# A change to a kernel

A Trainium2 kernel in raw Bass. Each change is traced through the code before it is run; then its result is given, and at the end why.

## The inputs

From the reference program:

~~~python
kernel_name = 'mk_macaron_d1_jaxref_r8_f1ea65'
~~~

The reference program's inputs, by name, type and shape:

~~~text
L0_attn_x: float32 [16, 512, 128]
L0_attn_w_q: float32 [128, 1024]
L0_attn_w_k: float32 [128, 1024]
L0_attn_w_v: float32 [128, 1024]
L0_attn_w_proj: float32 [1024, 128]
L0_attn_b_proj: float32 [128]
L0_attn_ln_gamma: float32 [128]
L0_attn_ln_beta: float32 [128]
L0_ffn_w_gate: float32 [352, 128]
L0_ffn_w_up: float32 [352, 128]
L0_ffn_w_down: float32 [128, 352]
~~~

## The kernel

This version passes the check below. Parts that the changes do not touch are left out, as marked.

~~~python
from contextlib import ExitStack
import concourse.bass as bass
from concourse import mybir
F32 = mybir.dt.float32
F32R = mybir.dt.float32r
I32 = mybir.dt.int32
ALU = mybir.AluOpType
ACT = mybir.ActivationFunctionType
AX = mybir.AxisListType
B, S, D = 16, 512, 128
NH, HD = 16, 64
PAIRS = NH // 2
NP = B * PAIRS
FF = 352
T = S // 128
BLK = 16
XB = D // BLK
HB = FF // BLK
FP = 384
FT = FP // 128
EXP_BITS = 0x40800000
ALPHA = 0.75 * 2.0 ** 22
BETA = 1.5 * 2.0 ** 22
# ... lines 24 to 28 left out
    def sb(self, name, shape, dt=F32):
        return self.ctx.enter_context(self.nc.sbuf_tensor(name, shape, dt))
    def ps(self, name, shape):
        return self.ctx.enter_context(self.nc.psum_tensor(name, shape, F32))
    def sem(self, name):
        return self.ctx.enter_context(self.nc.semaphore(name))
# ... lines 35 to 38 left out
class QuantSems:
    def __init__(self, mem, name):
# ... lines 41 to 44 left out
        self.exps = mem.sem(f"{name}_exps")
        self.magic = mem.sem(f"{name}_magic")
        self.added = mem.sem(f"{name}_added")
        self.grid = mem.sem(f"{name}_grid")
        self.quant = mem.sem(f"{name}_quant")
def make_program(nc, x_in, w_q, w_k, w_v, w_proj, b_proj, gamma_in, beta_in, w_gate, w_up, w_down, out):
    v, a, g, pe_ = nc.vector, nc.scalar, nc.gpsimd, nc.tensor
    x_g = x_in.rearrange("b (t p) d -> b p t d", p=128)
    out_g = out.rearrange("b (t p) d -> b p t d", p=128)
    with ExitStack() as whole:
        mem = Mem(nc, whole)
        ident = mem.sb("ident", [128, 128])
        neg_half = mem.sb("neg_half", [128, T])
        gamma = mem.sb("gamma", [128, D])
        beta = mem.sb("beta", [128, D])
# ... lines 60 to 67 stand in the diff
        s_const = mem.sem("s_const")
        s_wraw = mem.sem("s_wraw")
        def ffn_block(last):
            tag = "L" if last else "F"
            EPS2 = 1e-6 if last else 1e-5
            with ExitStack() as scope:
                m = Mem(nc, scope)
                two = range(2)
                xin = [m.sb(f"{tag}xin{i}", [128, T * D]) for i in two]
                xn = [m.sb(f"{tag}xn{i}", [128, T * D]) for i in two]
# ... lines 78 to 83 left out
                scale = [m.sb(f"{tag}scale{i}", [128, T * HB]) for i in two]
# ... lines 85 to 93 left out
                xout = [m.sb(f"{tag}xout{i}", [128, T * D]) for i in two]
# ... lines 95 to 191 left out
                def apply_norm(eng, srs, c, dst, src, i):
                    eng.wait_ge(srs, c + 1)
                    for t in range(T):
                        ins = v.tensor_scalar(dst[:, t * D:(t + 1) * D], src[:, t * D:(t + 1) * D],
                                              mean[i][:, t:t + 1], rstd[i][:, t:t + 1], ALU.subtract, ALU.mult)
                    return ins
                with nc.Block() as block:
                    @block.sync
                    def _(sp):
                        if not last:
                            wraw = h[1][:, 0:NW].rearrange("p (k f) -> p k f", k=3)
                            sp.wait_ge(s_pad, 1)
                            for k, w in enumerate((w_gate, w_up)):
                                sp.dma_start(wraw[:, k, 0:256].rearrange("p (t d) -> p t d", t=2),
                                             w[0:256, :].rearrange("(t p) d -> p t d", p=128)).then_inc(s_wraw, 16)
                                sp.dma_start(wraw[0:FF - 256, k, 256:384], w[256:FF, :]).then_inc(s_wraw, 16)
                            sp.dma_start(wraw[:, 2, 0:FF], w_down).then_inc(s_wraw, 16)
                            for i in two:
                                sp.dma_start(xin[i][:, :].rearrange("p (t d) -> p t d", t=T), x_g[i]).then_inc(s_x[i], 16)
# ... lines 211 to 231 stand in the diff
                            n = NW // BLK
                            src = h[1][:, 0:NW]
                            dve.wait_ge(s_wraw, 80)
                            quant_vector_a(dve, hs, n, 0, src, 1)
                            quant_vector_b(dve, hs, n, 0, 1)
                            quant_vector_c(dve, hs, n, 0, 1)
                            quant_vector_d(dve, hs, n, 0, 1)
# ... lines 239 to 245 stand in the diff
                                    norm_vector(dve, Y[:, bass.ds(2 * j + i, 1), :].rearrange("p o n -> p (o n)"), s_st2, s_mv2, 0, i)
                                for part in (aggr_vector, aggr_vector2, aggr_vector3, aggr_vector4):
                                    for i in two:
                                        part(dve, s_st2, s_mv2, s_ve2, 2 * j + i, EPS2, i)
                                for i in two:
                                    apply_norm(dve, s_rstd2, 2 * j + i, xn[i],
                                               Y[:, bass.ds(2 * j + i, 1), :].rearrange("p o n -> p (o n)"), i).then_inc(s_ln2, 1)
                                for i in two:
                                    dve.wait_ge(s_ln2, 2 * j + i + 1)
                                    v.tensor_tensor(xn[i][:, :].rearrange("p (t d) -> p t d", t=T),
                                                    xn[i][:, :].rearrange("p (t d) -> p t d", t=T),
                                                    gamma[:, :].rearrange("p (o d) -> p o d", o=1).broadcast_to([128, T, D]),
                                                    ALU.mult).then_inc(s_sc, 1)
                                for i in two:
                                    dve.wait_ge(s_sc, 6 * j + i + 1)
                                    v.tensor_tensor(xn[i][:, :].rearrange("p (t d) -> p t d", t=T),
                                                    xn[i][:, :].rearrange("p (t d) -> p t d", t=T),
                                                    beta[:, :].rearrange("p (o d) -> p o d", o=1).broadcast_to([128, T, D]),
# ... lines 264 to 272 stand in the diff
                                else:
                                    dve.wait_ge(s_x[i], 16 * (j + 1))
                                norm_vector(dve, xin[i], s_st, s_mv, 2 * j + i, i)
# ... lines 276 to 278 left out
                            for i in two:
                                if not last and not first:
                                    dve.wait_ge(s_hT_ps, 2 * j + i - 1)
                                    dve.wait_ge(s_y, 2 * j + i - 1)
                                apply_norm(dve, s_rstd, 2 * j + i, xn[i], xin[i], i).then_inc(s_xn, 1)
# ... lines 284 to 297 left out
                            for i in two:
                                for t in range(T):
                                    dve.wait_ge(s_silu, 8 * j + 4 * i + t + 1)
                                    v.tensor_tensor(h[i][:, t * FF:(t + 1) * FF], sg[i][:, t % 2, :],
                                                    pGU[:, t % 2, 1, 0:FF], ALU.mult).then_inc(s_h, 1)
# ... lines 303 to 313 left out
                            for i in two:
                                quant_vector_e(dve, hs, n, c + i, i)
                            for i in two:
# ... lines 317 to 323 stand in the diff
                            if not last:
# ... lines 325 to 331 stand in the diff
                                for i in two:
                                    apply_norm(dve, s_rstd2, 2 * j + i, xn[i], xout[i], i).then_inc(s_ln2, 1)
                        body(0, True)
                        with dve.Fori(1, B // 2) as j:
                            body(j, False)
                    @block.gpsimd
                    def _(pool):
                        if not last:
                            g.memset(h[1][:, :], 0.0).then_inc(s_pad, 1)
                            g.memset(ident[:, :], 0.0).then_inc(s_ident, 1)
                            g.memset(neg_half[:, :], -0.5).then_inc(s_ident, 1)
                            pool.wait_ge(s_ident, 2)
                            g.affine_select(out=ident[:, :], in_=ident[:, :], compare_op=ALU.not_equal, fill=1.0,
                                            base=0, pattern=[[-1, 128]], channel_multiplier=1).then_inc(s_ident, 1)
                        if not last:
# ... lines 347 to 353 stand in the diff
                        with pool.Fori(0, B // 2) as j:
                            if last:
                                for i in two:
# ... lines 357 to 411 left out
                    def _(pe):
# ... lines 413 to 424 left out
                        def body(j, first):
                            for i in two:
                                pe.wait_ge(xs.quant, 2 * j + i + 1)
                                if not first and not last:
                                    pe.wait_ge(s_hT, 2 * j + i - 1)
                                for t in range(T):
                                    ins = tr(pT[i][:, t * 128:(t + 1) * 128], hqT[i][:, 0, t * 128:(t + 1) * 128])
                                ins.then_inc(s_xqT_ps, 1)
                            for i in two:
                                pe.wait_ge(s_xqT, 2 * j + i + 1)
                                for t in range(T):
                                    if not (first and i == 0 and t < 2):
                                        pe.wait_ge(s_h, 8 * j + 4 * i + t - 1)
                                    for k in range(2):
                                        ins = pe_.matmul(pGU[:, t % 2, k, 0:FF], xqT[i][:, t * 128:(t + 1) * 128],
                                                         wguT[:, k, 0:FF], start=True, stop=True)
                                    ins.then_inc(s_gu, 1)
                            for i in two:
                                pe.wait_ge(hs.quant, 2 * j + W0 + i + 1)
                                for t in range(T):
                                    if not (first and i == 0 and t < 2):
                                        pe.wait_ge(s_hqT, 8 * j + 4 * i + t - 1)
                                    for c in range(FT):
                                        ins = tr(pH[t % 2][:, c * 128:(c + 1) * 128], q[i][:, t, c * 128:(c + 1) * 128])
                                    ins.then_inc(s_hqT_ps, 1)
                            for i in two:
                                for t in range(T):
                                    pe.wait_ge(s_hqT, 8 * j + 4 * i + t + 1)
                                    for c in range(FT):
                                        ins = pe_.matmul(pT[i][:, t * 128:(t + 1) * 128], hqT[i][:, c, t * 128:(t + 1) * 128],
                                                         wdT[:, c, :], start=c == 0, stop=c == FT - 1)
                                ins.then_inc(s_down, 1)
                            if not last:
                                for i in two:
                                    pe.wait_ge(s_ln2, 2 * j + i + 1)
                                    pe.wait_ge(s_res, 2 * j + i + 1)
                                    for t in range(T):
                                        ins = tr(pT[i][:, t * 128:(t + 1) * 128], xn[i][:, t * 128:(t + 1) * 128])
                                    ins.then_inc(s_hT_ps, 1)
                        body(0, True)
# ... lines 465 to 479 stand in the diff
        if not isinstance(count, int) or count > 0:
            eng.wait_ge(sem, count)
    def steps(eng, body):
        for j in range(LOOP.start):
# ... lines 484 to 518 stand in the diff
        s_xc = m.sem("s_xc")
        s_q = m.sem("s_q")
        s_k = m.sem("s_k")
# ... lines 522 to 684 stand in the diff
                def split_product(out, w, x):
# ... lines 686 to 777 stand in the diff
def kernel(**inputs):
    import numpy as _np
# ... lines 780 to 792 left out
~~~

## The check

Each version is built for the chip and then run in the instruction-level simulator with its race detector on. The run must end, and the outputs must be finite and agree with the reference within bounds. A version can fail by a data race, a semaphore race, a deadlock, NaN or inf, wrong values, a read of memory that it has not written, or a refusal by the build. The simulator fills memory that was never written with NaN and refuses most reads of bytes that still belong to an earlier tile.

## Change 1, to the kernel above

~~~diff
--- before.py
+++ after.py
@@ -60,8 +60,7 @@
         bproj = mem.sb("bproj", [128, D])
         wguT = mem.sb("wguT", [128, 2, FP])
         wdT = mem.sb("wdT", [128, FT, D])
-        wproj = mem.sb("wproj", [128, PAIRS, D])
-        X1 = mem.sb("X1", [128, B, T * D])
+        x1 = nc.dram_tensor("x1", (B, 128, T * D), F32, kind="Internal").ap()
         Y = mem.sb("Y", [128, B, T * D])
         xhT = mem.sb("xhT", [128, B * S])
         s_ident = mem.sem("s_ident")
@@ -211,21 +210,32 @@
                             sp.dma_start(gamma[:, :], gamma_in.rearrange("(a d) -> a d", a=1).broadcast_to([128, D])).then_inc(s_const, 16)
                             sp.dma_start(beta[:, :], beta_in.rearrange("(a d) -> a d", a=1).broadcast_to([128, D])).then_inc(s_const, 16)
                             sp.dma_start(bproj[:, :], b_proj.rearrange("(a d) -> a d", a=1).broadcast_to([128, D])).then_inc(s_const, 16)
-                            sp.dma_start(wproj[:, :, :], w_proj.rearrange("(j p) d -> p j d", p=128)).then_inc(s_const, 16)
-                            with sp.Fori(0, B // 2 - 1) as j:
-                                for i in two:
-                                    sp.wait_ge(s_res, 2 * j + i + 1)
+                            sp.wait_ge(s_const, 48)
+                        else:
+                            for i in two:
+                                sp.dma_start(xin[i][:, :], x1[i]).then_inc(s_x[i], 16)
+                        def store(k, i):
+                            if last:
+                                sp.dma_start(out_g[bass.ds(k, 1)].rearrange("o p t d -> (o p) t d"),
+                                             xout[i][:, :].rearrange("p (t d) -> p t d", t=T)).then_inc(s_out[i], 16)
+                            else:
+                                sp.dma_start(x1[bass.ds(k, 1)].rearrange("o p n -> (o p) n"),
+                                             xout[i][:, :]).then_inc(s_out[i], 16)
+                        with sp.Fori(0, B // 2 - 1) as j:
+                            for i in two:
+                                sp.wait_ge(s_res, 2 * j + i + 1)
+                                if last:
+                                    sp.dma_start(xin[i][:, :], x1[bass.ds(2 * j + i + 2, 1)]
+                                                 .rearrange("o p n -> (o p) n")).then_inc(s_x[i], 16)
+                                else:
                                     sp.dma_start(xin[i][:, :].rearrange("p (t d) -> p t d", t=T),
                                                  x_g[bass.ds(2 * j + i + 2, 1)].rearrange("o p t d -> (o p) t d")).then_inc(s_x[i], 16)
-                            sp.wait_ge(s_const, 64)
-                        else:
-                            with sp.Fori(0, B // 2) as j:
-                                for i in two:
-                                    sp.wait_ge(s_res, 2 * j + i + 1)
-                                    sp.dma_start(out_g[bass.ds(2 * j + i, 1)].rearrange("o p t d -> (o p) t d"),
-                                                 xout[i][:, :].rearrange("p (t d) -> p t d", t=T)).then_inc(s_out[i], 16)
-                            for i in two:
-                                sp.wait_ge(s_out[i], 16 * (B // 2))
+                                store(2 * j + i, i)
+                        for i in two:
+                            sp.wait_ge(s_res, B - 1 + i)
+                            store(B - 2 + i, i)
+                        for i in two:
+                            sp.wait_ge(s_out[i], 16 * (B // 2))
                     @block.vector
                     def _(dve):
                         if not last:
@@ -239,7 +249,7 @@
                             quant_vector_e(dve, hs, n, 0, 1)
                             quant_vector_f(dve, hs, n, 0, 1)
                         else:
-                            dve.wait_ge(s_const, 64)
+                            dve.wait_ge(s_const, 48)
                         def body(j, first):
                             if last:
                                 for i in two:
@@ -264,9 +274,8 @@
                                                     ALU.add).then_inc(s_sc, 1)
                                 for i in two:
                                     dve.wait_ge(s_sc, 6 * j + i + 3)
-                                    v.tensor_tensor(xin[i][:, :], xn[i][:, :],
-                                                    X1[:, bass.ds(2 * j + i, 1), :].rearrange("p o n -> p (o n)"),
-                                                    ALU.add).then_inc(s_sc, 1)
+                                    dve.wait_ge(s_x[i], 16 * (j + 1))
+                                    v.tensor_tensor(xin[i][:, :], xn[i][:, :], xin[i][:, :], ALU.add).then_inc(s_sc, 1)
                             for i in two:
                                 if last:
                                     dve.wait_ge(s_sc, 6 * j + i + 5)
@@ -317,7 +326,7 @@
                                 quant_vector_f(dve, hs, n, c + i, i)
                             for i in two:
                                 dve.wait_ge(s_down, 2 * j + i + 1)
-                                if last and not first:
+                                if not first:
                                     dve.wait_ge(s_out[i], 16 * j)
                                 v.scalar_tensor_tensor(xout[i][:, :], pT[i][:, :], 0.5, xin[i][:, :],
                                                        ALU.mult, ALU.add).then_inc(s_res, 1)
@@ -325,7 +334,6 @@
                                 for i in two:
                                     dve.wait_ge(s_res, 2 * j + i + 1)
                                     norm_vector(dve, xout[i], s_st2, s_mv2, 0, i)
-                                    v.tensor_copy(X1[:, bass.ds(2 * j + i, 1), :].rearrange("p o n -> p (o n)"), xout[i][:, :])
                                 for part in (aggr_vector, aggr_vector2, aggr_vector3, aggr_vector4):
                                     for i in two:
                                         part(dve, s_st2, s_mv2, s_ve2, 2 * j + i, EPS2, i)
@@ -347,7 +355,7 @@
                             quant_pool_a(pool, hs, NW // BLK, 0, h[1][:, 0:NW], 1)
                             quant_pool_b(pool, hs, NW // BLK, 0,
                                          blocks(q[1][:, :, :].rearrange("p t f -> p (t f)")[:, 0:NW]), 1)
-                            pool.wait_ge(s_const, 64)
+                            pool.wait_ge(s_const, 48)
                             pool.wait_ge(s_wT_ps, 3)
                         for i in two:
                             g.memset(q[i][:, :, FF:FP], 0.0)
@@ -465,15 +473,17 @@
                         with pe.Fori(1, B // 2) as j:
                             body(j, False)
         ffn_block(False)
-        attention(nc, w_q, w_k, w_v, ident, wproj, xhT, Y)
+        attention(nc, w_q, w_k, w_v, w_proj, ident, xhT, Y)
         ffn_block(True)
-def attention(nc, w_q, w_k, w_v, ident, wproj, xhT, Y):
+def attention(nc, w_q, w_k, w_v, w_proj, ident, xhT, Y):
     v, a, g, pe_ = nc.vector, nc.scalar, nc.gpsimd, nc.tensor
-    UNITS = 4 * NP
-    QT = 2
+    NX = 2 * NP
     KT = S // 128
+    UNITS = KT * NX
     LOOP = range(2, NP // 2)
     SCALE = float(HD) ** -0.5
+    VC = HD + 1
+    PC = D + 1
     def there(n, count):
         return not isinstance(n, int) or 0 <= n < count
     def wait(eng, sem, count):
@@ -484,35 +494,43 @@
             body(j)
         with eng.Fori(LOOP.start, LOOP.stop) as j:
             body(j)
-        for j in range(LOOP.stop, LOOP.stop + 2):
-            body(j)
+        body(LOOP.stop)
+    def half(hd):
+        return slice(64 * hd, 64 * hd + 64)
     with ExitStack() as scope:
         m = Mem(nc, scope)
         W = m.sb("W", [128, PAIRS, 3, 2, 128], F32R)
         wst = [m.sb(f"wst{i}", [128, 3, 2, 128], F32R) for i in range(2)]
+        wpa = m.sb("wpa", [VC, NH, PC])
         ones = m.sb("ones", [128, 1])
         xf = [m.sb(f"xf{i}", [128, S]) for i in range(2)]
         xc = [m.sb(f"xc{i}", [128, 2, S], F32R) for i in range(2)]
         QA = [m.sb(f"QA{i}", [128, 2, S], F32R) for i in range(2)]
+        QB = [m.sb(f"QB{i}", [128, 2, S], F32R) for i in range(2)]
         KA = [m.sb(f"KA{i}", [128, 2, S], F32R) for i in range(2)]
         KB = [m.sb(f"KB{i}", [128, 2, S], F32R) for i in range(2)]
-        V = [m.sb(f"V{i}", [128, KT, 128]) for i in range(2)]
-        E = [m.sb(f"E{i}", [128, QT, S]) for i in range(2)]
-        ET = [m.sb(f"ET{i}", [128, QT, KT * 128]) for i in range(2)]
-        O = [m.sb(f"O{i}", [128, KT, 128]) for i in range(2)]
-        OT = [m.sb(f"OT{i}", [128, S]) for i in range(2)]
-        nmax = m.sb("nmax", [128, 8, QT])
-        total = m.sb("total", [128, 8, QT])
-        recip = m.sb("recip", [128, 8, QT])
-        pS = [m.ps(f"pS{i}", [128, QT, S]) for i in range(2)]
-        pT = [m.ps(f"pTr{i}", [128, KT * 128]) for i in range(2)]
+        VA = [m.sb(f"VA{i}", [128, KT, 2, VC], F32R) for i in range(2)]
+        VB = [m.sb(f"VB{i}", [128, KT, 2, VC], F32R) for i in range(2)]
+        E = [m.sb(f"E{i}", [128, S]) for i in range(4)]
+        EH = [m.sb(f"EH{i}", [128, S], F32R) for i in range(4)]
+        EL = [m.sb(f"EL{i}", [128, S], F32R) for i in range(4)]
+        OT = [m.sb(f"OT{i}", [VC, S]) for i in range(2)]
+        nmax = [m.sb(f"nmax{i}", [128, KT]) for i in range(2)]
+        rcp = m.sb("rcp", [128, 4, 2])
+        pS = [m.ps(f"pS{i}", [128, S]) for i in range(2)]
+        pX = m.ps("pX", [128, 2, S])
+        pO = m.ps("pO", [128, S])
         pM = m.ps("pM", [128, S])
-        pO = m.ps("pO", [128, QT, 256])
+        pY = m.ps("pY", [128, 2, 256])
+        pR = m.ps("pR", [128, S])
         s_raw = m.sem("s_raw")
+        s_wp = m.sem("s_wp")
         s_whi = m.sem("s_whi")
         s_wsplit = m.sem("s_wsplit")
+        s_one = m.sem("s_one")
+        s_wpa = m.sem("s_wpa")
         s_zero = m.sem("s_zero")
-        s_one = m.sem("s_one")
+        s_ones = m.sem("s_ones")
         s_wst = [m.sem(f"s_wst{i}") for i in range(2)]
         s_xf = [m.sem(f"s_xf{i}") for i in range(2)]
         s_xhi = m.sem("s_xhi")
@@ -522,163 +540,190 @@
         s_v = m.sem("s_v")
         s_qhi = m.sem("s_qhi")
         s_khi = m.sem("s_khi")
+        s_vhi = m.sem("s_vhi")
         s_qlo = m.sem("s_qlo")
         s_klo = m.sem("s_klo")
-        s_kdup = [m.sem(f"s_kdup{i}") for i in range(2)]
-        s_vsaved = m.sem("s_vsaved")
+        s_vlo = m.sem("s_vlo")
+        s_xs = m.sem("s_xs")
+        s_max = m.sem("s_max")
+        s_mrow = m.sem("s_mrow")
+        s_mcopy = m.sem("s_mcopy")
         s_scores = m.sem("s_scores")
-        s_max = m.sem("s_max")
         s_exp = m.sem("s_exp")
-        s_tr = [m.sem(f"s_tr{i}") for i in range(QT)]
-        s_et = [m.sem(f"s_et{i}") for i in range(QT)]
+        s_eh = m.sem("s_eh")
+        s_el = m.sem("s_el")
         s_pv = m.sem("s_pv")
-        s_recip = m.sem("s_recip")
-        s_o = m.sem("s_o")
-        s_oT = m.sem("s_oT")
-        s_oTsaved = m.sem("s_oTsaved")
+        s_ot = m.sem("s_ot")
         s_proj = m.sem("s_proj")
+        s_rcp = m.sem("s_rcp")
         s_y = m.sem("s_yadd")
-        raw = [E[0], E[1], ET[0]]
+        raw = E + xf
         with nc.Block() as block:
             @block.sync
             def _(sp):
                 for k, w in enumerate((w_q, w_k, w_v)):
-                    sp.dma_start(raw[k][:, :, :].rearrange("p a n -> p (a n)"), w).then_inc(s_raw, 16)
-                sp.wait_ge(s_wsplit, 3)
+                    for c in range(2):
+                        sp.dma_start(raw[2 * k + c][:, :], w[:, c * 512:c * 512 + 512]).then_inc(s_raw, 16)
+                sp.wait_ge(s_wpa, 1)
+                sp.dma_start(wpa[0:HD, :, 0:D], w_proj.rearrange("(h p) d -> p h d", p=HD)).then_inc(s_wp, 16)
+                sp.wait_ge(s_wsplit, 6)
                 for i in range(2):
                     sp.dma_start(wst[i][:, :, :, :].bitcast(F32), W[:, i, :, :, :].bitcast(F32)).then_inc(s_wst[i], 16)
                     sp.dma_start(xf[i][:, :], xhT[:, 0:S]).then_inc(s_xf[i], 16)
-                def swap(i, par):
-                    for hd in range(2):
-                        sp.wait_ge(s_khi, 2 * i + 1 + hd)
-                        p, to = slice(64 * hd, 64 * hd + 64), slice(64 - 64 * hd, 128 - 64 * hd)
-                        sp.dma_start(KA[par][to, hd, :].bitcast(F32), KA[par][p, hd, :].bitcast(F32)).then_inc(s_kdup[par], 16)
+                sp.wait_ge(s_wp, 16)
                 with sp.Fori(0, NP // 2 - 1) as j:
                     for par in range(2):
                         i = 2 * j + par
-                        swap(i, par)
                         sp.wait_ge(s_v, i + 1)
                         sp.dma_start(wst[par][:, :, :, :].bitcast(F32),
                                      W[:, bass.ds((i + 2) % PAIRS, 1), :, :, :]
                                      .rearrange("p o k h n -> p (o k) h n").bitcast(F32)).then_inc(s_wst[par], 16)
                         sp.wait_ge(s_xc, i + 1)
                         sp.dma_start(xf[par][:, :], xhT[:, bass.ds(((j + 1) // 4) * S, S)]).then_inc(s_xf[par], 16)
-                for par in range(2):
-                    swap(NP - 2 + par, par)
             @block.gpsimd
             def _(pool):
                 g.memset(ones[:, :], 1.0).then_inc(s_one, 1)
+                pool.wait_ge(s_one, 1)
+                def split_hi(i, k, par):
+                    pool.wait_ge(s_xf[par], 16 * k)
+                    wait(pool, s_v, i - 1)
+                    g.tensor_tensor(xc[par][:, 0, :], xf[par][:, :], ones[:, :].broadcast_to([128, S]),
+                                    ALU.mult).then_inc(s_xhi, 1)
+                def split_lo(i, par):
+                    pool.wait_ge(s_xhi, i + 1)
+                    g.tensor_tensor(xc[par][:, 1, :], xf[par][:, :], xc[par][:, 0, :].bitcast(F32),
+                                    ALU.subtract).then_inc(s_xc, 1)
+                split_hi(0, 1, 0)
+                split_lo(0, 0)
                 def body(j):
                     for par in range(2):
                         i = 2 * j + par
-                        if there(i, NP):
-                            pool.wait_ge(s_xf[par], 16 * (j + 1))
-                            wait(pool, s_v, i - 1)
-                            g.tensor_tensor(xc[par][:, 0, :], xf[par][:, :], ones[:, :].broadcast_to([128, S]), ALU.mult).then_inc(s_xhi, 1)
-                            pool.wait_ge(s_xhi, i + 1)
-                            g.tensor_tensor(xc[par][:, 1, :], xf[par][:, :], xc[par][:, 0, :].bitcast(F32),
-                                            ALU.subtract).then_inc(s_xc, 1)
-                pool.wait_ge(s_one, 1)
-                body(0)
-                with pool.Fori(1, NP // 2) as j:
+                        for s in range(8):
+                            n = 8 * (i - 1) + s
+                            if there(n - 1, UNITS):
+                                u = (s - 1) % 4
+                                pool.wait_ge(s_eh, n)
+                                g.tensor_tensor(EL[u][:, :], E[u][:, :], EH[u][:, :].bitcast(F32),
+                                                ALU.subtract).then_inc(s_el, 1)
+                            if s == 1 and there(i + 1, NP):
+                                split_hi(i + 1, j + 1 + par, 1 - par)
+                            if s == 5 and there(i + 1, NP):
+                                split_lo(i + 1, 1 - par)
+                for j in range(LOOP.start):
                     body(j)
+                with pool.Fori(LOOP.start, LOOP.stop - 1) as j:
+                    body(j)
+                body(LOOP.stop - 1)
+                body(LOOP.stop)
             @block.scalar
             def _(act):
                 for k in range(3):
-                    act.wait_ge(s_raw, 48)
-                    a.activation(W[:, :, k, 0, :], raw[k][:, :, :].rearrange("p a (j n) -> p (a j) n", n=128),
-                                 ACT.Copy).then_inc(s_whi, 1)
+                    for c in range(2):
+                        act.wait_ge(s_raw, 96)
+                        a.activation(W[:, 4 * c:4 * c + 4, k, 0, :], raw[2 * k + c][:, :].rearrange("p (j n) -> p j n", n=128),
+                                     ACT.Copy).then_inc(s_whi, 1)
                 def body(j):
                     for par in range(2):
                         i = 2 * j + par
-                        for s in range(4):
-                            n = 4 * (i - 1) + s
-                            slot = 4 * par + s
-                            if there(n - 1, UNITS):
-                                u = (slot - 1) % 8
-                                act.wait_ge(s_max, n)
-                                wait(act, s_tr[1], n - 2)
-                                for t in range(QT):
-                                    ins = a.activation(E[u % 2][:, t, :], pS[u % 2][:, t, :], ACT.Exp,
-                                                       bias=nmax[:, u, t:t + 1], accum_out=total[:, u, t:t + 1])
-                                ins.then_inc(s_exp, 1)
-                            if there(n - 2, UNITS):
-                                u = (slot - 2) % 8
-                                act.wait_ge(s_tr[0], n - 1)
-                                wait(act, s_pv, n - 3)
-                                a.activation(ET[u % 2][:, 0, :], pT[0][:, :], ACT.Copy).then_inc(s_et[0], 1)
-                            if s == 0 and there(i, NP):
+                        for s in range(8):
+                            n = 8 * (i - 1) + s
+                            x = 2 * (i - 1) + s // 4
+                            if s % 4 == 3 and there(x - 1, NX):
+                                act.wait_ge(s_pv, 4 * x)
+                                wait(act, s_proj, 2 * x - 4)
+                                a.activation(OT[(s // 4 + 1) % 2][:, :], pO[0:VC, :], ACT.Copy).then_inc(s_ot, 1)
+                            if s % 4 == 3 and there(x + 1, NX):
+                                hd = (s // 4 + 1) % 2
+                                to = QB[1 - par if s == 3 else par]
+                                act.wait_ge(s_mrow, x + 2)
+                                row = 64 * (1 - hd)
+                                a.activation(to[row:row + 1, hd, :], pR[0:1, :], ACT.Copy).then_inc(s_mcopy, 1)
+                            if there(n, UNITS):
+                                act.wait_ge(s_scores, n + 1)
+                                wait(act, s_el, n - 3)
+                                a.activation(E[s % 4][:, :], pS[s % 2][:, :], ACT.Exp).then_inc(s_exp, 1)
+                            if s < 2 and there(i, NP):
                                 act.wait_ge(s_q, i + 1)
                                 for hd in range(2):
-                                    p = slice(64 * hd, 64 * hd + 64)
-                                    a.activation(QA[par][p, hd, :], pM[p, :], ACT.Copy, scale=SCALE).then_inc(s_qhi, 1)
-                            if s == 1 and there(i, NP):
+                                    a.activation((QA, QB)[s][par][half(hd), hd, :], pM[half(hd), :], ACT.Copy,
+                                                 scale=SCALE).then_inc(s_qhi, 1)
+                            if s in (2, 3) and there(i, NP):
                                 act.wait_ge(s_k, i + 1)
                                 for hd in range(2):
-                                    p = slice(64 * hd, 64 * hd + 64)
-                                    a.activation(KA[par][p, hd, :], pM[p, :], ACT.Copy).then_inc(s_khi, 1)
-                            if s == 2 and there(i - 3, NP):
-                                act.wait_ge(s_oT, i - 2)
-                                wait(act, s_proj, j - 2 + par)
-                                a.activation(OT[1 - par][:, :], pM[:, :], ACT.Copy).then_inc(s_oTsaved, 1)
-                            if s == 3 and there(i, NP):
+                                    to = half(hd) if s == 2 else half(1 - hd)
+                                    a.activation(KA[par][to, hd, :], pM[half(hd), :], ACT.Copy).then_inc(s_khi, 1)
+                            if s == 5 and there(i, NP):
                                 act.wait_ge(s_v, i + 1)
-                                wait(act, s_pv, 4 * (i - 1))
-                                a.activation(V[par][:, :, :].rearrange("p t n -> p (t n)"), pM[:, :],
-                                             ACT.Copy).then_inc(s_vsaved, 1)
+                                a.activation(VA[par][:, :, :, 0:HD],
+                                             pM[:, :].rearrange("p (t h d) -> p t h d", t=KT, h=2),
+                                             ACT.Copy).then_inc(s_vhi, 1)
                 steps(act, body)
             @block.vector
             def _(dve):
+                v.memset(wpa[:, :, :], 0.0).then_inc(s_zero, 1)
+                dve.wait_ge(s_zero, 1)
+                v.memset(wpa[HD:VC, :, D:PC], 1.0).then_inc(s_wpa, 1)
+                for k in range(3):
+                    for c in range(2):
+                        dve.wait_ge(s_whi, 2 * k + c + 1)
+                        v.tensor_tensor(W[:, 4 * c:4 * c + 4, k, 1, :], raw[2 * k + c][:, :].rearrange("p (j n) -> p j n", n=128),
+                                        W[:, 4 * c:4 * c + 4, k, 0, :].bitcast(F32), ALU.subtract).then_inc(s_wsplit, 1)
                 for i in range(2):
-                    v.memset(KB[i][64:128, 0, :].bitcast(F32), 0.0)
-                    v.memset(KB[i][0:64, 1, :].bitcast(F32), 0.0).then_inc(s_zero, 1)
-                for k in range(3):
-                    dve.wait_ge(s_whi, k + 1)
-                    v.tensor_tensor(W[:, :, k, 1, :], raw[k][:, :, :].rearrange("p a (j n) -> p (a j) n", n=128),
-                                    W[:, :, k, 0, :].bitcast(F32), ALU.subtract).then_inc(s_wsplit, 1)
-                def lo_parts(i, s_hi, s_lo, hi, dst, par, swap, scale):
+                    for t in (QB[i], KB[i]):
+                        v.memset(t[:, :, :].bitcast(F32), 0.0).then_inc(s_zero, 1)
+                    v.memset(VA[i][:, :, :, HD:VC].bitcast(F32), 1.0)
+                    v.memset(VB[i][:, :, :, HD:VC].bitcast(F32), 0.0)
+                dve.wait_ge(s_zero, 5)
+                for i in range(2):
                     for hd in range(2):
-                        p = slice(64 * hd, 64 * hd + 64)
-                        to = slice(64 - 64 * hd, 128 - 64 * hd) if swap else p
-                        dve.wait_ge(s_hi, 2 * i + 1 + hd)
-                        ins = v.scalar_tensor_tensor(dst[to, hd, :], pM[p, :], scale, hi[p, hd, :].bitcast(F32),
-                                                     ALU.mult, ALU.subtract)
+                        row = 64 * (1 - hd)
+                        v.memset(KB[i][row:row + 1, hd, :].bitcast(F32), 1.0).then_inc(s_ones, 1)
+                def lo_parts(i, s_hi, s_lo, hi, dst, swap, scale):
+                    for hd in range(2):
+                        dve.wait_ge(s_hi, 4 * i + 1 + hd)
+                        ins = v.scalar_tensor_tensor(dst[half(1 - hd if swap else hd), hd, :], pM[half(hd), :], scale,
+                                                     hi[half(hd), hd, :].bitcast(F32), ALU.mult, ALU.subtract)
                     ins.then_inc(s_lo, 1)
                 def body(j):
                     for par in range(2):
                         i = 2 * j + par
-                        for s in range(4):
-                            n = 4 * (i - 1) + s
-                            slot = 4 * par + s
-                            if there(n - 4, UNITS):
-                                u = (slot - 4) % 8
-                                hd, half = (s // 2), s % 2
-                                dve.wait_ge(s_pv, n - 3)
-                                dve.wait_ge(s_exp, n - 3)
-                                v.reciprocal(recip[:, u, :], total[:, u, :]).then_inc(s_recip, 1)
-                            if there(n, UNITS):
-                                dve.wait_ge(s_scores, n + 1)
-                                v.tensor_reduce(nmax[:, slot, :], pS[slot % 2][:, :, :], AX.X, ALU.max,
+                        for s in range(8):
+                            n = 8 * (i - 1) + s
+                            x = 2 * (i - 1) + s // 4
+                            c = 2 * (x - 2) + s % 4 // 2
+                            b = 2 * (s // 4) + s % 4 // 2
+                            if there(n - 1, UNITS):
+                                u = (s - 1) % 4
+                                dve.wait_ge(s_exp, n)
+                                wait(dve, s_pv, n - 4)
+                                v.tensor_copy(EH[u][:, :], E[u][:, :]).then_inc(s_eh, 1)
+                            if s % 2 == 0 and there(x - 2, NX):
+                                dve.wait_ge(s_proj, c + 1)
+                                v.reciprocal(rcp[:, b, :], pY[:, :, D]).then_inc(s_rcp, 1)
+                            if s % 4 in (1, 2) and there(x + 1, NX):
+                                u = s % 4 - 1
+                                dve.wait_ge(s_xs, 2 * (x + 1) + u + 1)
+                                wait(dve, s_mrow, x)
+                                v.tensor_reduce(nmax[(s // 4 + 1) % 2][:, 2 * u:2 * u + 2], pX[:, :, :], AX.X, ALU.max,
                                                 negate=True).then_inc(s_max, 1)
-                            if there(n - 4, UNITS):
-                                dve.wait_ge(s_recip, n - 3)
-                                wait(dve, s_oT, i - 3)
-                                v.tensor_tensor(O[par][:, QT * half:QT * half + QT, 64 * hd:64 * hd + 64],
-                                                pO[:, :, 0:64],
-                                                recip[:, u, :].rearrange("p (t o) -> p t o", o=1)
-                                                .broadcast_to([128, QT, 64]), ALU.mult).then_inc(s_o, 1)
-                            if there(n - 2, UNITS):
-                                u = (slot - 2) % 8
-                                dve.wait_ge(s_tr[1], n - 1)
-                                v.tensor_copy(ET[u % 2][:, 1, :], pT[1][:, :]).then_inc(s_et[1], 1)
-                            if s == 0 and there(i, NP):
-                                lo_parts(i, s_qhi, s_qlo, QA[par], QA[par], par, True, SCALE)
                             if s == 1 and there(i, NP):
-                                lo_parts(i, s_khi, s_klo, KA[par], KB[par], par, False, 1.0)
-                            if s == 3 and par == 0 and there(j - 2, NP // 2):
-                                dve.wait_ge(s_proj, j - 1)
-                                row = Y[:, bass.ds((j - 2) // 4, 1), :].rearrange("p o n -> p (o n)")
-                                v.tensor_tensor(row, pM[:, :], row, ALU.add).then_inc(s_y, 1)
+                                lo_parts(i, s_qhi, s_qlo, QA[par], QA[par], True, SCALE)
+                            if s == 3 and there(i, NP):
+                                lo_parts(i, s_khi, s_klo, KA[par], KB[par], False, 1.0)
+                            if s % 2 == 0 and there(x - 2, NX):
+                                dve.wait_ge(s_rcp, c + 1)
+                                wait(dve, s_y, c - 1)
+                                for t in range(2):
+                                    row = Y[:, bass.ds((i - 2) // 8 if isinstance(j, int) else (j - 1) // 4, 1),
+                                            (2 * (s % 4 // 2) + t) * D:(2 * (s % 4 // 2) + t + 1) * D].rearrange("p o d -> p (o d)")
+                                    ins = v.scalar_tensor_tensor(row, pY[:, t, 0:D], rcp[:, b, t:t + 1], row,
+                                                                 ALU.mult, ALU.add)
+                                ins.then_inc(s_y, 1)
+                            if s == 5 and there(i, NP):
+                                dve.wait_ge(s_vhi, i + 1)
+                                v.tensor_tensor(VB[par][:, :, :, 0:HD],
+                                                pM[:, :].rearrange("p (t h d) -> p t h d", t=KT, h=2),
+                                                VA[par][:, :, :, 0:HD].bitcast(F32), ALU.subtract).then_inc(s_vlo, 1)
                 steps(dve, body)
             @block.tensor
             def _(pe):
@@ -686,92 +731,86 @@
                     for n, (k, l) in enumerate(((0, 0), (0, 1), (1, 0))):
                         ins = pe_.matmul(out, w[k], x[l], start=n == 0, stop=n == 2)
                     return ins
-                pe.wait_ge(s_zero, 2)
+                pe.wait_ge(s_ones, 4)
+                pe.wait_ge(s_wp, 16)
+                pe.wait_ge(s_wpa, 1)
                 def body(j):
                     for par in range(2):
                         i = 2 * j + par
                         xs = [xc[par][:, k, :] for k in range(2)]
-                        for s in range(4):
-                            n = 4 * (i - 1) + s
-                            slot = 4 * par + s
+                        for s in range(8):
+                            n = 8 * (i - 1) + s
+                            x = 2 * (i - 1) + s // 4
+                            if s % 4 == 3 and there(x + 1, NX):
+                                pe.wait_ge(s_max, 2 * (x + 2))
+                                wait(pe, s_mcopy, x + 1)
+                                for t in range(KT):
+                                    ins = pe_.transpose(pR[0:1, t * 128:(t + 1) * 128],
+                                                        nmax[(s // 4 + 1) % 2][:, t:t + 1], ident[:, :])
+                                ins.then_inc(s_mrow, 1)
+                            if s % 2 == 0 and there(x - 2, NX):
+                                c = 2 * (x - 2) + s % 4 // 2
+                                pe.wait_ge(s_ot, x - 1)
+                                wait(pe, s_y, c)
+                                for t in range(2):
+                                    q0 = (2 * (s % 4 // 2) + t) * 128
+                                    ins = pe_.matmul(pY[:, t, 0:PC], OT[s // 4][:, q0:q0 + 128],
+                                                     wpa[:, bass.ds((x - 2) % NH, 1), :].rearrange("p o d -> p (o d)"),
+                                                     start=True, stop=True)
+                                ins.then_inc(s_proj, 1)
                             if there(n, UNITS):
-                                hd, half, pp = s // 2, s % 2, 1 - par
+                                hd, kt, pp = s // 4, s % 4, 1 - par
                                 if s == 0:
-                                    pe.wait_ge(s_qlo, i)
+                                    pe.wait_ge(s_qhi, 4 * i)
                                     pe.wait_ge(s_klo, i)
-                                    pe.wait_ge(s_kdup[pp], 32 * (j + par))
+                                if kt == 0:
+                                    pe.wait_ge(s_mcopy, x + 1)
                                 wait(pe, s_exp, n - 1)
-                                for t in range(QT):
-                                    qt = QT * half + t
-                                    qa = QA[pp][:, hd, qt * 128:(qt + 1) * 128]
-                                    pe_.matmul(pS[slot % 2][:, t, :], qa, KA[pp][:, hd, :], start=True, stop=False)
-                                    ins = pe_.matmul(pS[slot % 2][:, t, :], qa, KB[pp][:, hd, :], start=False, stop=True)
-                                ins.then_inc(s_scores, 1)
-                            if there(n - 2, UNITS):
-                                u = (slot - 2) % 8
-                                pe.wait_ge(s_exp, n - 1)
-                                for t in range(QT):
-                                    wait(pe, s_et[t], n - 2)
-                                    for kt in range(KT):
-                                        ins = pe_.transpose(pT[t][:, kt * 128:(kt + 1) * 128],
-                                                            E[u % 2][:, t, kt * 128:(kt + 1) * 128], ident[:, :])
-                                    ins.then_inc(s_tr[t], 1)
+                                cols = slice(kt * 128, kt * 128 + 128)
+                                pe_.matmul(pS[s % 2][:, :], KA[pp][:, hd, cols], QA[pp][:, hd, :], start=True, stop=False)
+                                pe_.matmul(pS[s % 2][:, :], KB[pp][:, hd, cols], QB[pp][:, hd, :], start=False,
+                                           stop=True).then_inc(s_scores, 1)
                             if s == 0 and there(i, NP):
                                 pe.wait_ge(s_wst[par], 16 * (j + 1))
                                 pe.wait_ge(s_xc, i + 1)
-                                wait(pe, s_vsaved, i)
-                                if par == 1:
-                                    wait(pe, s_y, j - 1)
+                                wait(pe, s_vlo, i)
                                 split_product(pM[:, :], [wst[par][:, 0, k, :] for k in range(2)], xs).then_inc(s_q, 1)
-                            if s == 1 and there(i, NP):
+                            if s == 2 and there(i, NP):
                                 pe.wait_ge(s_qlo, i + 1)
+                                pe.wait_ge(s_qhi, 4 * i + 4)
                                 split_product(pM[:, :], [wst[par][:, 1, k, :] for k in range(2)], xs).then_inc(s_k, 1)
-                            if s == 2 and there(i - 3, NP):
-                                pe.wait_ge(s_o, 4 * (i - 2))
-                                if there(i, NP):
-                                    pe.wait_ge(s_klo, i + 1)
-                                else:
-                                    pe.wait_ge(s_vsaved, NP)
-                                    pe.wait_ge(s_oTsaved, i - 3)
-                                    pe.wait_ge(s_y, j - 2 + par)
-                                for t in range(KT):
-                                    ins = pe_.transpose(pM[:, t * 128:(t + 1) * 128], O[1 - par][:, t, :], ident[:, :])
-                                ins.then_inc(s_oT, 1)
-                            if s == 3 and there(i, NP):
-                                wait(pe, s_oTsaved, i - 2)
-                                if not there(i - 3, NP):
-                                    pe.wait_ge(s_klo, i + 1)
+                            if s == 4 and there(i, NP):
+                                pe.wait_ge(s_klo, i + 1)
+                                pe.wait_ge(s_khi, 4 * i + 4)
                                 for t in range(KT):
                                     ins = split_product(pM[:, t * 128:(t + 1) * 128],
                                                         [xc[par][:, k, t * 128:(t + 1) * 128] for k in range(2)],
                                                         [wst[par][:, 2, k, :] for k in range(2)])
                                 ins.then_inc(s_v, 1)
                             if there(n - 3, UNITS):
-                                u = (slot - 3) % 8
-                                hd, half = u // 2 % 2, u % 2
-                                pp = 1 - par if s == 3 else par
-                                for t in range(QT):
-                                    pe.wait_ge(s_et[t], n - 2)
-                                if s == 3:
-                                    pe.wait_ge(s_vsaved, i)
-                                wait(pe, s_o, n - 3)
-                                for t in range(QT):
-                                    for kt in range(KT):
-                                        ins = pe_.matmul(pO[:, t, 0:64], ET[u % 2][:, t, kt * 128:(kt + 1) * 128],
-                                                         V[pp][:, kt, hd * 64:hd * 64 + 64],
-                                                         start=kt == 0, stop=kt == KT - 1)
-                                ins.then_inc(s_pv, 1)
-                            if s == 3 and par == 0 and there(j - 2, NP // 2):
-                                if there(i, NP):
-                                    pe.wait_ge(s_vsaved, i + 1)
-                                pe.wait_ge(s_oTsaved, i - 2)
-                                pr = (2 * (j - 2)) % PAIRS
-                                for t in range(KT):
-                                    for k in range(2):
-                                        ins = pe_.matmul(pM[:, t * 128:(t + 1) * 128], OT[k][:, t * 128:(t + 1) * 128],
-                                                         wproj[:, bass.ds(pr + k, 1), :].rearrange("p o d -> p (o d)"),
-                                                         start=k == 0, stop=k == 1)
-                                ins.then_inc(s_proj, 1)
+                                u, kt = (s - 3) % 8, (s - 3) % 4
+                                hd, pp = u // 4, (par if s < 3 else 1 - par)
+                                pe.wait_ge(s_el, n - 2)
+                                if u == 0:
+                                    pe.wait_ge(s_vlo, i)
+                                if kt == 0:
+                                    wait(pe, s_ot, x if s % 4 == 3 else x - 1)
+                                lhs = (VB[pp][:, kt, hd, :], VA[pp][:, kt, hd, :])
+                                pe_.matmul(pO[0:VC, :], lhs[1], EH[kt][:, :], start=kt == 0, stop=False)
+                                pe_.matmul(pO[0:VC, :], lhs[1], EL[kt][:, :], start=False, stop=False)
+                                pe_.matmul(pO[0:VC, :], lhs[0], EH[kt][:, :], start=False,
+                                           stop=kt == KT - 1).then_inc(s_pv, 1)
+                            if s % 4 < 2 and there(x + 1, NX):
+                                hd, pp = (s // 4 + 1) % 2, (1 - par if s < 4 else par)
+                                if s == 4:
+                                    pe.wait_ge(s_qlo, i + 1)
+                                    pe.wait_ge(s_khi, 4 * i + 4)
+                                wait(pe, s_max, 2 * (x + 1) + s % 4)
+                                for t in range(2):
+                                    q0 = (2 * (s % 4) + t) * 128
+                                    ins = pe_.matmul(pX[:, t, :], QA[pp][:, hd, q0:q0 + 128], KA[pp][:, hd, :],
+                                                     start=True, stop=True)
+                                ins.then_inc(s_xs, 1)
                 steps(pe, body)
 _INS = ["L0_attn_x", "L0_attn_w_q", "L0_attn_w_k", "L0_attn_w_v", "L0_attn_w_proj", "L0_attn_b_proj",
         "L0_attn_ln_gamma", "L0_attn_ln_beta", "L0_ffn_w_gate", "L0_ffn_w_up", "L0_ffn_w_down"]
~~~

### Trace

1. Hunks in order.
- `wproj` and `X1` leave SBUF; `x1` becomes an Internal DRAM tensor.
- FFN sync: `s_const` total 48; both passes load `xin` and store `xout` on `s_x`, `s_out`, `s_res`.
- Vector and pool `s_const` waits go from 64 to 48.
- The last-pass residual reads `xin[i]` after `s_x[i]`; the `s_out` wait covers both passes; the `X1` copy goes.
- Attention: `NX`=256, `UNITS`=1024, `steps` ends at j=64; new `wpa`, `QB`, `VA`, `VB`, `E/EH/EL`, `OT`, `nmax`, `rcp`, PSUM `pS,pX,pO,pM,pY,pR`; `raw = E + xf`; all five engine bodies rewritten.

2. FFN. Three constant DMAs give 48. The reload of `xin[i]` waits `s_res >= 2j+i+1`, raised by the last reader of `xin[i]`. Loads per slot: 1+7=8, matching `16*(j+1)` up to 128. Stores: 7+1=8, matching `16 * (B // 2)`. `xout[i]` is rewritten at trip j after `s_out[i] >= 16*j`. The `x1` stores are awaited before the first block ends.

3. Space. PSUM banks: pS 2, pX 2, pO, pM, pY, pR one each: 8. SBUF per partition, attention: Y 32, xhT 32, constants about 6.5, W 24, wst 6, wpa 16·129·4=8256 B, xf 4, xc/QA/QB/KA/KB 40, VA/VB about 8.1, E/EH/EL 24, OT 4: about 189 KiB, under 208.

4. Start-up. `xf` as raw staging is reloaded only after `s_wsplit >= 6`. Can pool's `s_xf >= 16` see raw data? That count comes only from the reload. `wpa`: zeroed, then the ones column after `s_zero >= 1`, DMA after `s_wpa`, PE waits `s_wp` and `s_wpa`. `s_zero` reaches 1+4=5. `QB` memsets precede `s_zero` 5, hence `s_ones`, PE's start, `s_q`, and ACT's `QB` writes. The `VA/VB` column memsets for slot 1 follow the last `s_zero` increment but precede the `s_ones` increments on the vector queue, which the Trainium skill (PSUM — Partial Sum Buffer) calls strict FIFO; the first reader also waits `s_vlo`, a later vector increment.

5. `pM` chain for pair i. `s_qhi`: QA copies give 4i+1, 4i+2, QB copies 4i+3, 4i+4. K matmul waits `s_qlo i+1`, `s_qhi 4i+4`. V waits `s_klo i+1`, `s_khi 4i+4`. Next Q waits `s_vlo i`, which follows `s_vhi`. Every overwrite of `pM` is ordered.

6. Can ACT and DVE read `pM` together? i=0: ACT at s=1 copies `pM[0:64]`, `pM[64:128]` to QB after `s_q >= 1` only. DVE `lo_parts` reads `pM[0:64]` after `s_qhi >= 1` and `pM[64:128]` after `s_qhi >= 2`. ACT's QB copy of `pM[0:64]` follows its two QA copies, with no wait on `s_qlo`; nothing orders it against DVE's read of the same bank and quadrants. Before the change ACT's two copies left only different quadrants overlapping. The same holds at s=3 for K against `s_khi 4i+1`. The same PSUM page states that two engines on one bank × quadrant collide, reads against reads included. This is an unordered PSUM bank conflict from the first pair on.

7. Other banks. `pX`: PE writes unit 2(x+1)+u after `s_max >= 2(x+1)+u`, the previous reduce done; x=-1: counts 0 (skipped), 1. `pY`: proj c waits `s_y >= c`; the reciprocal precedes via `s_rcp`. `pR`: transposes wait `s_mcopy x+1`. `pO`: s=3, u=0, head x waits `s_ot >= x`, the copy of head x-1. `pS`: `s_exp n-1`. All close.

8. `E` ring. ACT writes `E[n%4]` after `s_el >= n-3`: EL of unit n-4 done, and through `s_eh` the EH copy. `EH` waits `s_pv n-4` for unit n-1, so PV of n-5 is done. `EL[u]` rewrite waits `s_eh n`, inheriting that. First `E` write follows `s_wsplit 6` via `wst` and PE.

9. Parity reuse. `QA[par]` is written at pair i, s=0 after `s_q i+1`; scores of pair i-2 ended in step i-1, earlier on PE, and matmuls complete in order. `VA[par]`: PV of pair i-2 issues through s=2 of step i; the write waits `s_v i+1` from s=4. `VB` follows `s_vhi`. Max row: step i, s=3 writes `QB[1-par]` row 0, hd 1 (pair i-1); s=7 writes `QB[par]` row 64, hd 0. The waits on `s_mrow` come from PE after the older scores. Readers wait `s_mcopy x+1`. `nmax` rewrite waits `s_mrow x`, two heads back.

10. Arithmetic. QA=[qhi;qlo], KA=[khi;khi], QB=[qhi;-max], KB=[klo;1]: scores minus max, transposed. The max row is rounded to float32r, but normalisation cancels it. Row 64 of `pO` is the sum; `wpa[64,:,128]=1` carries it to `pY[:,:,128]`. `Y` row: j=1, par=0 gives (i-2)//8=0; loop gives (j-1)//4, equal; j=64: 15. `Y` same-row reuse is c-2: wait `s_y c-1` covers it. Who initialises `Y` is left out.

11. Tail. PE runs to j=64, i=128,129. Last scores n=1023 at i=128, s=7; PV through i=129, s=2; OT of head 255 at x=256 (i=129, s=3), `s_pv >= 1024`. Proj needs `there(x-2, NX)`: x=257 at s=4,6 handles head 255 with `s_ot >= 256`. Complete.

12. Static guards. In the loop j=2..63, i reaches 127; x+1 max is 254, all valid for ACT, DVE, PE. Pool peels j=63 for `i+1`=128. At i=128: s=3 gives head 255 valid; s=4 gives 256, skipped. At i=128, s=0, x+1=255 uses `QA[1]`, hd 1. `split_hi(i+1, j+1+par)`: pair 1 needs `s_xf[1] >= 16`? j=0, par=0 gives 16; pair 2: 32. Correct.

13. Deadlock at step 0. PE s=0 Q; ACT s=0,1; DVE s=1; PE s=2 K; ACT s=2,3; DVE s=3; PE s=4 V, pX; s=5 waits `s_max 1`, from DVE s=5 reduce, issued before `s_vhi` wait. s=7 needs `s_max 2`, DVE s=6. Middle: PE s=3 PV waits `s_ot x`, ACT s=3 needs `s_pv 4x`, issued s=2. Proj at s=0 needs OT from previous s=7. ACT s=3 mcopy needs PE s=3 transposes, ahead of scores. Pool `split_lo(i+1)` at s=5 feeds the next step. No cycle.

14. Legality. `pY[:, t, 0:129]` is fp32; DVE ops take one PSUM tensor input. float32r matmuls with M=65 (`VC`) are new; the Trainium skill mentions M=70 but does not say whether 65 is accepted for float32r, so a refusal stays open. Each compute engine waits on many register-valued counts in a larger loop; that limit cannot be read here.

15. Weighing. No deadlock, space or value fault was found. The unordered ACT and DVE reads of `pM` in step 6 are present at pair 0 and every pair; they are read against read, so a detector that follows bytes alone would let them pass, but the bank rule counts them. A build refusal over M=65 is possible and unproven. The forecast is a data race by PSUM bank conflict on `pM`.

Verdict before the run: it fails with a data race (chance of passing: 42 in 100).

### Result

The version failed with a data race.

~~~text
PsumBankConflict: PSUM bank conflict (core 0): DVE READ(pM) and the earlier Activation READ(pM) both use PSUM bank 5, partitions 0-31, and nothing orders them: the earlier instruction is Activation instruction #205 and engine DVE is only synchronized with Activation instructions through #203.
Prior Instruction I-1278 : ACT Activation wait:S[s_q]>=1 out=[dt.float32r@QB0_set:[[1024, 64], [1, 512]]] in=[dt.float32@pM_set:[[512, 64], [1, 512]], 0, 0.125, 0] func=ActivationFunctionType.Copy  update:S[s_qhi]++1
Current Instruction I-1690 : DVE TensorScalarPtr wait:S[s_qhi]>=1 out=[dt.float32r@QA0_set+65536:[[1024, 64], [1, 512]]] in=[dt.float32@pM_set:[[512, 64], [1, 512]], 0.125, dt.float32@QA0_set:[[1024, 64], [1, 512]]] op0=AluOpType.mult reverse0=False op1=AluOpType.subtract reverse1=False apply_transpose=False is_tensor_scalar_addr=False is_scalar_tensor_tensor=True is_tensor_tensor_scan=False negate_second_output=False 
~~~

## Trying a fix

Step 6 found it. ACT I-1278 (#205) copies `pM[0:64]` to `QB0` and DVE I-1690 reads it on `s_qhi` 1, synchronized only through #203. `lo_parts` must wait for all four ACT copies, `4 * i + 4`; that also mends K at s=3.

~~~diff
--- before.py
+++ after.py
@@ -681,5 +681,5 @@
                 def lo_parts(i, s_hi, s_lo, hi, dst, swap, scale):
                     for hd in range(2):
-                        dve.wait_ge(s_hi, 4 * i + 1 + hd)
+                        dve.wait_ge(s_hi, 4 * i + 4)
                         ins = v.scalar_tensor_tensor(dst[half(1 - hd if swap else hd), hd, :], pM[half(hd), :], scale,
                                                      hi[half(hd), hd, :].bitcast(F32), ALU.mult, ALU.subtract)
~~~

Every DVE read of `pM` for Q and K now follows ACT's fourth copy. The longer wait could close a cycle, but ACT's copies at s=1 and s=3 need only the scores of that same s, the transposes fed by the reduce at s=2, and `s_el` counts whose EH copies DVE issued earlier. V is already ordered by `s_vhi`, and the other banks close by their counts. A later race or value fault hidden by this early stop is the main risk, and a smaller one. Chance of passing: 85 in 100.

The patched version passed the check.

The run confirms that `4 * i + 4` removes the conflict and that the longer wait closes no cycle; the patched version was not run on a chip. It cures the fault for Q and K. "must wait for all four": `4 * i + 3 + hd` covers each half, so hd 0 gives up some overlap. "need only": ACT also waits on `s_q` or `s_k`, and at s=3 on `s_pv` and `s_proj`.

## Why change 1 failed

The deciding rule is in the message and in the Trainium skill, "PSUM — Partial Sum Buffer": two engines on one bank × quadrant collide, two reads included. In the old kernel ScalarE read each half of `pM` once for Q and once for K, and DVE's wait `2 * i + 1 + hd` covered that read. A chip would be harmed when the reads overlap: that page reports status 1004 and wrong data for colliding readers.

The trace in hindsight. The forecast was right, and step 6 decided it. The result settles step 15's doubt: the detector counts read against read by bank × quadrant. It also settles step 14: the build accepted float32r matmuls with `VC`=65 and the loop's waits. Step 6's second fault, K against `s_khi`, is mended in the patched version by the same line, since both calls go through `lo_parts`. Step 10 left the initialisation of `Y` to unprinted lines; the patched version's outputs agree with the reference. Step 3's "constants about 6.5" agrees with the printed shapes (6672 B), and its total leaves out only `ones`, `nmax` and `rcp`, 68 bytes of data per partition.

To carry over. When a change adds another ScalarE or VectorE read of a PSUM tile that the other engine also reads, recount the shared semaphore. Each reader's wait must cover every access by the other engine to that bank × quadrant that is not ordered after the read, reads included, not only the copy whose output it consumes.
